# A change to a kernel

A Trainium2 kernel in raw Bass. Each change is traced through the code before it is run; then its result is given, and at the end why.

## The inputs

From the reference program:

~~~python
kernel_name = 'mk_decoder_preln_d4_seqx_r4_38baa7'
~~~

The reference program's inputs, by name, type and shape:

~~~text
x: float32 [16, 128, 256]
ctx_768: float32 [16, 128, 192]
L0_attn_Wq: float32 [256, 256]
L0_attn_bq: float32 [256]
L0_attn_Wk: float32 [256, 256]
L0_attn_bk: float32 [256]
L0_attn_Wv: float32 [256, 256]
L0_attn_bv: float32 [256]
L0_attn_Wo: float32 [256, 256]
L0_attn_bo: float32 [256]
L0_xattn_Wq: float32 [256, 256]
L0_xattn_bq: float32 [256]
L0_xattn_Wk: float32 [192, 256]
L0_xattn_bk: float32 [256]
L0_xattn_Wv: float32 [192, 256]
L0_xattn_bv: float32 [256]
L0_xattn_Wo: float32 [256, 256]
L0_xattn_bo: float32 [256]
L0_xattn_ln_gamma: float32 [256]
L0_xattn_ln_beta: float32 [256]
L0_ffn_Wr: float32 [256, 32]
L0_ffn_br: float32 [32]
L0_ffn_Wg_s: float32 [256, 128]
L0_ffn_bg_s: float32 [128]
L0_ffn_Wu_s: float32 [256, 128]
L0_ffn_bu_s: float32 [128]
L0_ffn_Wd_s: float32 [128, 256]
L0_ffn_bd_s: float32 [256]
L0_ffn_Wg: float32 [32, 256, 128]
L0_ffn_bg: float32 [32, 128]
L0_ffn_Wu: float32 [32, 256, 128]
L0_ffn_bu: float32 [32, 128]
L0_ffn_Wd: float32 [32, 128, 256]
L0_ffn_bd: float32 [32, 256]
L1_attn_W_q: float32 [256, 256]
L1_attn_W_k: float32 [256, 256]
L1_attn_W_v: float32 [256, 256]
L1_attn_W_o: float32 [256, 256]
L1_attn_centers: float32 [16, 64, 16]
L1_attn_log_scales: float32 [16, 64]
L1_attn_amplitudes: float32 [16, 64]
L1_xattn_Wq: float32 [256, 1024]
L1_xattn_Wk: float32 [192, 1024]
L1_xattn_Wv: float32 [192, 1024]
L1_xattn_Wo: float32 [1024, 256]
L1_xattn_bo: float32 [256]
L1_ffn_w_gate: float32 [1024, 256]
L1_ffn_w_up: float32 [1024, 256]
L1_ffn_w_down: float32 [256, 1024]
L2_attn_norm_w: float32 [256]
L2_attn_out_w_blk: float32 [256, 512]
L2_attn_out_b_blk: float32 [256]
L2_attn_f_in_w: float32 [1288, 256]
L2_attn_f_conv_w: float32 [768, 4]
L2_attn_f_conv_b: float32 [768]
L2_attn_f_dt_bias: float32 [8]
L2_attn_f_A_log: float32 [8]
L2_attn_f_D: float32 [8]
L2_attn_f_gnorm_w: float32 [512]
L2_attn_f_out_w: float32 [256, 512]
L2_attn_b_in_w: float32 [1288, 256]
L2_attn_b_conv_w: float32 [768, 4]
L2_attn_b_conv_b: float32 [768]
L2_attn_b_dt_bias: float32 [8]
L2_attn_b_A_log: float32 [8]
L2_attn_b_D: float32 [8]
L2_attn_b_gnorm_w: float32 [512]
L2_attn_b_out_w: float32 [256, 512]
L2_xattn_Wq: float32 [256, 512]
L2_xattn_Wk: float32 [192, 512]
L2_xattn_Wv: float32 [192, 512]
L2_xattn_Wout: float32 [512, 256]
L2_xattn_bout: float32 [256]
L2_ffn_Wg: float32 [256, 8]
L2_ffn_W1: float32 [8, 256, 512]
L2_ffn_W2: float32 [8, 512, 256]
L3_attn_proj_w: float32 [256, 256]
L3_attn_proj_b: float32 [256]
L3_attn_wq: float32 [16, 16, 16]
L3_attn_wk: float32 [16, 16, 16]
L3_xattn_Wq: float32 [256, 512]
L3_xattn_Wk: float32 [192, 512]
L3_xattn_Wv: float32 [192, 512]
L3_xattn_Wo: float32 [512, 256]
L3_xattn_bo: float32 [256]
L3_ffn_W_fc: float32 [1024, 256]
L3_ffn_b_fc: float32 [1024]
L3_ffn_A_fc: float32 [16, 256]
L3_ffn_B_fc: float32 [1024, 16]
L3_ffn_W_proj: float32 [256, 1024]
L3_ffn_b_proj: float32 [256]
L3_ffn_A_proj: float32 [16, 1024]
L3_ffn_B_proj: float32 [256, 16]
~~~

## The kernel

This version passes the check below. Parts that the changes do not touch are left out, as marked.

~~~python
from contextlib import ExitStack, contextmanager
import itertools
from itertools import count
import numpy as np
import concourse.bass as bass
from concourse import mybir
F32 = mybir.dt.float32
BF16 = mybir.dt.bfloat16
F32R = mybir.dt.float32r
I32 = mybir.dt.int32
ALU = mybir.AluOpType
ACT = mybir.ActivationFunctionType
AX = mybir.AxisListType
P = 128
BATCH, SEQ, DIM = 16, 128, 256
KD = DIM // P
CTX = 192
GROUP = 4
GROUPS = BATCH // GROUP
GT = GROUP * SEQ
TOKENS = BATCH * SEQ
PAD = 32
# ... lines 23 to 26 left out
def sl(i, n=P):
    return slice(i * n, (i + 1) * n)
# ... lines 29 to 31 left out
        self.turn = self.count = self.names = self.due = 0
        self.side, self.coming, self.issued, self.mine = "left", [], [0, 0], 1
# ... lines 34 to 37 left out
    k.turn = 1 - k.turn
# ... lines 39 to 93 left out
        self.engine, self.sem, self.count = engine, sem, 0
# ... lines 95 to 99 left out
    part = Part("load", "loaded")
    @part.sync
    def _(sp, s):
        for dst, src in pairs:
# ... lines 104 to 108 left out
    for dst, src in k.coming:
# ... lines 110 to 118 left out
    part = Part("land", "late")
    @part.sync
    def _(sp, s):
        for dst, src in late:
# ... lines 123 to 131 left out
def gemm_part(k, title, jobs, banks=range(8)):
    nc = k.nc
    B = len(banks)
    place, counts = [], {"act": 0, "dve": 0}
    for _, _, _, engine, _ in jobs:
        place.append((engine, counts[engine]))
        counts[engine] += 1
    part = Part(title, "product_ready act_took dve_took")
# ... lines 140 to 173 left out
def keep_warm(k, bank, count):
    ones = k.ones[:, :].bitcast(BF16)
    for _ in range(count):
        k.nc.tensor.matmul(bank.rearrange("p (a n) -> p a n", a=2), ones[:, 0:P], ones.unsqueeze(1).broadcast_to([P, 2, 2 * P]), start=True, stop=True)
# ... lines 178 to 203 left out
def feature_jobs(dst, weights, source, rows, width, bias=None, n0=0):
# ... lines 205 to 235 left out
def norm_part(k, g, dst, banks=(0, 1), all_tokens=None):
    nc = k.nc
    part = Part("norm", "step measured rooted normed turned")
# ... lines 239 to 276 left out
def norm_phase(k, g, dst, all_tokens=None):
    side_by_side(k, (norm_part(k, g, dst, all_tokens=all_tokens), 1))
def sb(k, stack, name, shape, dtype=F32):
    k.names += 1
    return stack.enter_context(k.nc.sbuf_tensor(f"{name}_{k.names}", shape, dtype, side=k.side))
# ... lines 282 to 284 left out
    k.side = {"left": "right", "right": "left"}[mine]
    yield
    k.side = mine
# ... lines 288 to 306 left out
def l0_attn(k):
# ... lines 308 to 310 left out
    with ExitStack() as stack:
# ... lines 312 to 318 left out
        side = sb(k, stack, "side", [P, 2])
# ... lines 320 to 388 left out
        with phase(k, "attention", names) as (block, s_):
# ... lines 390 to 399 left out
            def _(pe):
# ... lines 401 to 435 left out
                def turn(b, r):
# ... lines 437 to 462 left out
                for s in slots:
                    jobs = jobs_of(s)
                    coming, here, done = 0 <= s + 1 < BATCH, 0 <= s < BATCH, 0 <= s - 1 < BATCH
# ... lines 466 to 487 left out
            def _(dve):
                link = Link(dve, s_["step"])
                v_ = nc.vector
                def peak(b, r):
# ... lines 492 to 521 left out
                    v_.tensor_tensor(k.x[:, b, :], project_bank, k.x[:, b, :], ALU.add).then_inc(s_["added"], 1)
# ... lines 523 to 616 left out
                    nc.gpsimd.tensor_tensor(x, x, bo[:, :].unsqueeze(1).broadcast_to([P, GROUP, DIM]), ALU.add).then_inc(s_["biased"], 1)
# ... lines 618 to 631 left out
def cross_attention(k, layer, heads, wo_name, bo_name, kept=None, ternary_ahead=False):
# ... lines 633 to 638 left out
    with ExitStack() as stack:
# ... lines 640 to 659 left out
        peak, total, share = (sb(k, stack, f"attn_{m}", [P, 2, 2, 4]) for m in ("peak", "total", "share"))
# ... lines 661 to 667 left out
        def place(n):
# ... lines 669 to 694 left out
        with phase(k, "cross", names) as (block, s_):
# ... lines 696 to 711 left out
            def _(pe):
                done = {"double": 0, "project": 0, "xturn": 0}
# ... lines 714 to 772 left out
                def turn(n):
# ... lines 774 to 906 left out
                    v_.tensor_tensor(x, first_bank[:, 0:DIM], x, ALU.add).then_inc(s_["added"], 1)
# ... lines 908 to 1001 left out
                    nc.gpsimd.tensor_tensor(x, x, bo[:, :].unsqueeze(1).broadcast_to([P, GROUP, DIM]), ALU.add).then_inc(s_["biased"], 1)
# ... lines 1003 to 1017 left out
class Kept:
    JOBS = [(kind, g, i) for g in range(GROUPS) for kind in ("keys", "values") for i in range(2)]
    PIECES = 3 * len(JOBS)
    def __init__(self, k, stack, layer, ring):
        nc = k.nc
        self.k, self.layer, self.RING = k, layer, ring
        self.keys, self.values = (nc.dram_tensor(f"{layer}_{m}", (GROUPS, P, 4 * 512), F32, kind="Internal").ap().rearrange(
            "g p (a n) -> g p a n", a=4) for m in ("keys", "values"))
        self.made, self.took = (stack.enter_context(nc.semaphore(f"{layer}_{m}")) for m in ("made", "took"))
        self.stored = [stack.enter_context(nc.semaphore(f"{layer}_stored{r}")) for r in range(ring)]
# ... lines 1028 to 1040 left out
        job, part = divmod(number, 3)
# ... lines 1042 to 1063 left out
    def store(self, sp, job, staging):
        kind, g, i = self.JOBS[job]
        sp.wait_ge(self.took, job + 1)
        dst = (self.keys if kind == "keys" else self.values)[g][:, 2 * i:2 * i + 2, :]
# ... lines 1068 to 1080 left out
def l0_xattn(k):
# ... lines 1082 to 1085 left out
    with ExitStack() as stack:
# ... lines 1087 to 1092 left out
        side = sb(k, stack, "side", [P, 2])
# ... lines 1094 to 1123 left out
        def jobs_of(s):
            g, jj = group_of(s), step_of(s)
            first, second, late = (), (), []
            if in_group(g):
                if jj < 2:
                    first, second = ("qk", g, 2 * jj), ("qk", g, 2 * jj + 1)
                elif jj == 2:
                    first, second = ("v", g, 0), ("v", g, 1)
                else:
                    first, second = ("k", g, 0), ("k", g, 1)
# ... lines 1134 to 1158 left out
        with phase(k, "attention", names) as (block, s_):
# ... lines 1160 to 1168 left out
            def _(pe):
# ... lines 1170 to 1187 left out
                def make(job):
# ... lines 1189 to 1191 left out
                    if job_before(at) is not None:
                        by, done = taken_by[job_before(at)]
# ... lines 1194 to 1217 left out
                def turn(b, r):
# ... lines 1219 to 1242 left out
                for s in slots:
                    first, second, late = jobs_of(s)
                    coming, here, done = 0 <= s + 1 < BATCH, 0 <= s < BATCH, 0 <= s - 1 < BATCH
# ... lines 1246 to 1274 left out
            def _(dve):
                link = Link(dve, s_["step"])
                v_ = nc.vector
                def peak(b, r):
# ... lines 1279 to 1385 left out
                for s in slots:
                    first, second, late = jobs_of(s)
# ... lines 1388 to 1432 left out
            def _(act):
# ... lines 1434 to 1460 left out
                for s in slots:
                    first, second, late = jobs_of(s)
# ... lines 1463 to 1540 left out
def l0_ffn(k):
    nc = k.nc
    E, TOP, INNER = 32, 8, 128
# ... lines 1544 to 1546 left out
    FIRST = (0, 4, 12)
    CHUNKS = ((0,), (1, 2), (3,))
# ... lines 1549 to 1556 left out
    with ExitStack() as stack:
# ... lines 1558 to 1561 left out
        before = sb(k, stack, "before", [P, P])
# ... lines 1563 to 1565 left out
        first = a + b + [(before[:, :], k.w["before"]), (inner[0][:, :], k.w["inner4"]), (inner[1][:, :], k.w["inner8"]),
# ... lines 1567 to 1589 left out
        place = sb(k, stack, "place", [P, GROUP * TOP])
        index = sb(k, stack, "index", [P, FIRST[2], TOP], mybir.dt.uint32)
# ... lines 1592 to 1625 left out
        JOBS = (("x", 0, 0), ("x", 0, 1), ("route", 0), ("x", 1, 0), ("x", 1, 1), ("x", 2, 0), ("x", 2, 1),
# ... lines 1627 to 1666 left out
        with phase(k, "experts", names) as (block, s), ExitStack() as more:
# ... lines 1668 to 1674 left out
            def job_made(engine, job):
                engine.wait_ge(s["made"], JOBS.index(job) + 1)
# ... lines 1677 to 1700 left out
            def _(pool):
# ... lines 1702 to 1719 left out
                for g in range(2):
                    for u in range(BEGIN[g + 1] - 8, BEGIN[g + 1]):
                        written(pool, u)
                    for t in range(FIRST[g], FIRST[g] + SIZES[g]):
                        if t >= 2:
                            pool.wait_ge(s["combined"], t - 1)
                        for c in range(TOP):
                            pool.wait_ge(s["out_taken"], gather_at(g, TOP * (t - FIRST[g]) + c))
                            nc.gpsimd.indirect_dma_start(rows[:, TOP * (t % 2) + c, :], None, back_dram[g][:, :],
                                                         bass.IndirectOffsetOnAxis(index[:, t, c:c + 1], 0)).then_inc(k.gathered[t % 2], 16)
            @block.tensor
            def _(pe):
# ... lines 1732 to 1780 left out
                def turn(m):
# ... lines 1782 to 1905 left out
            def _(dve):
# ... lines 1907 to 1969 left out
                def rank(g):
# ... lines 1971 to 1992 left out
                    for half, chunk in enumerate(CHUNKS[g]):
# ... lines 1994 to 2000 left out
                        v.tensor_copy(index_of(sl(chunk, GROUP)).rearrange("p t c -> p (t c)"), place[:, :]).then_inc(s["indexed"], 1)
# ... lines 2002 to 2036 left out
                def combine(t, c):
# ... lines 2038 to 2040 left out
                    if c == TOP - 1:
                        last.then_inc(s["combined"], 1)
# ... lines 2043 to 2085 left out
def l2_ffn(k):
    nc = k.nc
    n = "L2_ffn_"
    E, INNER, TOP = 8, 512, TOKENS // 8
# ... lines 2090 to 2096 left out
    with ExitStack() as stack:
# ... lines 2098 to 2100 left out
        same, earlier, before, inner, order = (sb(k, stack, m, [P, P]) for m in ("same", "earlier", "before", "inner", "order"))
        starts = sb(k, stack, "starts", [P, TILES, E])
        constants = [(bits, "bits"), (same, "same"), (earlier, "earlier"), (before, "before"), (inner, "inner"), (order, "order")]
        kept = k.kept["L3_xattn"]
        first = a + kept.tables(stack) + [(dst[:], k.w[m]) for dst, m in constants] + [(starts[:, :, :], k.w["starts"])]
# ... lines 2106 to 2111 left out
        peak = sb(k, stack, "peak", [P, BATCH])
# ... lines 2113 to 2117 left out
        place = sb(k, stack, "place", [P, BATCH])
        index, share = k.place_back, k.share_back
# ... lines 2120 to 2156 left out
        with phase(k, "route", names) as (block, s), ExitStack() as more:
            for m in names2.split():
                s[m] = more.enter_context(nc.semaphore(f"experts_{m}"))
# ... lines 2160 to 2177 left out
            def _(pool):
                pool.wait_ge(s["normed"], BATCH)
                pool.wait_ge(s["indexed"], 1)
                for t in range(BATCH):
                    nc.gpsimd.indirect_dma_start(rows_dram[:, :], bass.IndirectOffsetOnAxis(index[:, t:t + 1], 0), rows[:, t, :], None).then_inc(k.scattered[3], 16)
                pool.wait_ge(k.scattered[3], 16 * BATCH)
            @block.tensor
            def _(pe):
# ... lines 2186 to 2230 left out
                def turn(i):
# ... lines 2232 to 2295 left out
            def _(dve):
# ... lines 2297 to 2313 left out
                v.tensor_tensor(by_token(probs), logits, to_all(peak), ALU.subtract).then_inc(s["shifted"], 1)
# ... lines 2315 to 2317 left out
                v.tensor_tensor(by_token(probs), by_token(probs), to_all(peak), ALU.mult).then_inc(s["divided"], 1)
# ... lines 2319 to 2345 left out
                v.tensor_tensor(by_token(mine), by_token(chosen), to_all(peak), ALU.is_equal).then_inc(s["marked"], 1)
# ... lines 2347 to 2358 left out
                v.tensor_copy(index[:, :], place[:, :]).then_inc(s["indexed"], 1)
# ... lines 2360 to 2386 left out
def l3_ffn(k):
# ... lines 2388 to 2396 left out
    with ExitStack() as stack:
# ... lines 2398 to 2426 left out
        with phase(k, "feed", names) as (block, s):
            @block.sync
            def _(sp):
                fetch_next(k, sp)
                for g in range(GROUPS):
                    for half in range(KD):
                        sp.wait_ge(s["added"], KD * g + half + 1)
                        sp.dma_start(out[:, sl(g, GROUP), sl(half)], k.x[:, sl(g, GROUP), sl(half)]).then_inc(s["stored"], 16)
                sp.wait_ge(s["stored"], 16 * GROUPS * KD)
            @block.tensor
            def _(pe):
# ... lines 2438 to 2443 left out
                def turn(g):
# ... lines 2445 to 2502 left out
                def back(g, half):
# ... lines 2504 to 2507 left out
                    else:
                        pe.wait_ge(s["added"], KD * (g - 1) + half + 1)
# ... lines 2510 to 2540 left out
            def _(dve):
# ... lines 2542 to 2544 left out
                def peak(which):
# ... lines 2546 to 2601 left out
                def add(g, half):
                    dve.wait_ge(s["backed"], KD * g + half + 1)
                    x = k.x[:, sl(g, GROUP), sl(half)]
                    v.tensor_tensor(x, k.ps[:, TURN[half], :].rearrange("p (j c) -> p j c", j=GROUP), x, ALU.add).then_inc(s["added"], 1)
# ... lines 2606 to 2701 left out
def l1_attn(k):
    nc = k.nc
    H, D, C = 16, 16, 64
    PAIRS, T, R = H // 2, 2, 4
# ... lines 2706 to 2708 left out
    with ExitStack() as stack:
# ... lines 2710 to 2725 left out
        TOP, LAST = 8, BATCH - GROUP
# ... lines 2727 to 2755 left out
        JOBS = [w for g in SLOTS for w in slot_work(g) if w[0] != "round"]
# ... lines 2757 to 2766 left out
        with phase(k, "affinity", names) as (block, s):
            def job_made(engine, job):
                engine.wait_ge(s["made"], JOBS.index(job) + 1)
            def job_taken(engine, job):
                for by in takers(job):
                    engine.wait_ge(s[f"{by}_took"], sum(by in takers(j) for j in JOBS[:JOBS.index(job) + 1]))
            def round_done(engine, name, work):
                engine.wait_ge(s[name], R * (ROUNDS.index(work) + 1))
            @block.sync
            def _(sp):
                for pairs, name in ((a, "wq_in"), (b, "wk_in"), (tables, "tables"), (c, "wv_in"), (d, "wo_in")):
                    for dst, src in pairs:
                        sp.dma_start(dst, src).then_inc(s[name], 16)
# ... lines 2780 to 2782 left out
            def _(pe):
# ... lines 2784 to 2791 left out
                def measure(work):
# ... lines 2793 to 2796 left out
                    pe.wait_ge(s["squared"], COPIES.index((kind, g, T - 1)) + 1)
# ... lines 2798 to 2885 left out
            def _(act):
                def raise_round(work):
                    _, kind, g, t = work
                    act.wait_ge(s["rounds"], ROUNDS.index(work) + 1)
                    if g:
                        job_made(act, ("pool", g - 1, GROUP - 1) if kind == "k" else ("mix", g - 1, T - 1))
                    for b in range(R):
                        p = R * t + b
                        if kind == "k":
                            done = nc.scalar.activation(near_k[:, p, :], k.ps[:, b, :], ACT.Exp)
                        else:
                            done = nc.scalar.activation(near_q[:, p, :], k.ps[:, b, :], ACT.Exp, bias=shift[:, p:p + 1], scale=scales[:, p:p + 1])
                        done.then_inc(s["exped"], 1)
# ... lines 2899 to 2932 left out
            def _(dve):
# ... lines 2934 to 3019 left out
                def combine(i, c):
# ... lines 3021 to 3024 left out
                    if c == TOP - 1:
                        last.then_inc(s["combined"], 1)
# ... lines 3027 to 3045 left out
                for g in SLOTS:
                    later = g + 2 if g + 2 in (0, 2, 3) else None
                    steps = [] if later is None else [norm, measure]
                    for work in slot_work(g):
# ... lines 3050 to 3053 left out
                        if work[0] == "round":
# ... lines 3055 to 3058 left out
                            if at == 2 * GROUP - 1:
                                dve.wait_ge(s["combined"], GROUP)
# ... lines 3061 to 3070 left out
            def _(pool):
# ... lines 3072 to 3075 left out
                for job in COPIES:
# ... lines 3077 to 3080 left out
                    for last in {3: (0, 1), 6: (2,), 7: (3,)}.get(COPIES.index(job), ()):
                        if last >= 2:
                            pool.wait_ge(s["combined"], last - 1)
# ... lines 3084 to 3086 left out
def l1_ffn(k):
# ... lines 3088 to 3090 left out
    CHUNK = 512
# ... lines 3092 to 3095 left out
    with ExitStack() as stack:
# ... lines 3097 to 3111 left out
        peak, inverse = sb(k, stack, "peak", [P, GROUP]), sb(k, stack, "inverse", [P, GROUP])
# ... lines 3113 to 3115 left out
        kept = k.kept["L2_xattn"]
# ... lines 3117 to 3134 left out
        JOBS = [job for slot in range(-1, GROUPS + 1) for job in jobs_of(slot)]
# ... lines 3136 to 3144 left out
        with phase(k, "ternary", names) as (block, s):
            def job_made(engine, job):
                engine.wait_ge(s["made"], JOBS.index(job) + 1)
            def job_taken(engine, job):
                by = TAKER[job[0]]
                engine.wait_ge(s[f"{by}_took"], sum(TAKER[j[0]] == by for j in JOBS[:JOBS.index(job) + 1]))
            @block.sync
            def _(sp):
                for dst, src in c:
                    sp.dma_start(dst, src).then_inc(s["late_down"], 16)
                for dst, src in kept_tables:
                    sp.dma_start(dst, src).then_inc(s["late_context"], 16)
# ... lines 3157 to 3161 left out
            def _(pe):
                def context(slot):
                    if slot == 0:
                        pe.wait_ge(s["late_context"], 16 * len(kept_tables))
                    for job in kept_in(slot):
                        if job == 4 * slot:
                            first = JOBS.index(jobs_of(slot)[0])
# ... lines 3169 to 3215 left out
                def unit(g, m):
# ... lines 3217 to 3224 left out
                    for i, (out, sem) in enumerate(((gate_bank(u), s["gated"]), (up_bank(u), s["upped"]))):
# ... lines 3226 to 3376 left out
def l2_attn(k):
# ... lines 3378 to 3381 left out
    JOBS = CH + M
# ... lines 3383 to 3385 left out
    FIRST = 6
    n = "L2_attn_"
    ways = "fb"
    with ExitStack() as stack:
# ... lines 3390 to 3502 left out
        with phase(k, "scan", names) as (block, s):
# ... lines 3504 to 3508 left out
            def _(pe):
# ... lines 3510 to 3580 left out
                def turn(u, j):
# ... lines 3582 to 3655 left out
            def _(act):
# ... lines 3657 to 3664 left out
                def start(u, m):
                    job = JOBS * u + ORDER.index(("channel", m))
# ... lines 3667 to 3684 left out
                def copy_gate(u, m):
                    job = JOBS * u + ORDER.index(("gate", m))
# ... lines 3687 to 3689 left out
                def take_gate(u, m):
                    job = JOBS * u + ORDER.index(("gate", m))
# ... lines 3692 to 3740 left out
            def _(pool):
                g_ = nc.gpsimd
                for u in range(-2, UNITS + 1):
# ... lines 3744 to 3750 left out
                    if g is not None:
# ... lines 3752 to 3758 left out
                        last.then_inc(s["biased"], 1)
# ... lines 3760 to 3774 left out
            def _(dve):
# ... lines 3776 to 3784 left out
                def tap(u, m):
                    dve.wait_ge(s["started"], CH * u + m + 1)
                    source = k.ps[:, 2 + (JOBS * u + ORDER.index(("channel", m))) % 3, :].rearrange("p (j t) -> p j t", j=GROUP)
# ... lines 3788 to 3810 left out
                def norm(g):
                    need(dve, "rooted", g)
                    need(dve, "biased", g)
# ... lines 3814 to 3862 left out
                def mean(u):
                    dve.wait_ge(s["square_sums"], u + 1)
                    need(dve, "added", GROUP * (u - 1))
# ... lines 3866 to 3868 left out
                def skip(u, m):
                    dve.wait_ge(s["mixed"], M * u + m + 1)
                    v.scalar_tensor_tensor(y[u % 2][:, m, :], conved[u % 2][:, m, :], small[way(u), "D"][:, m:m + 1],
                                           k.ps[:, 5 + (9 * u + 5 + m) % 2, :], ALU.mult, ALU.add).then_inc(s["skipped"], 1)
                def add(u, j):
                    if j == 0:
                        dve.wait_ge(s["scaled"], u + 1)
                        dve.wait_ge(s["biased"], u // 2 + 1)
                    dve.wait_ge(s["left"], GROUP * u + j + 1)
                    x = k.x[:, GROUP * (u // 2) + j, :]
                    v.scalar_tensor_tensor(x, k.ps[:, j % 2, 0:DIM], scale[u % 2][:, j:j + 1], x, ALU.mult, ALU.add).then_inc(s["added"], 1)
# ... lines 3880 to 3910 left out
def l3_attn(k):
    nc = k.nc
    H, D = 16, 16
    QT = TOKENS // P
    PAIRS, TILE = H // 2, P // 2
    Q_PARTS, K_PARTS, PLACES = (0, 0, 1), (0, 1, 0), (0, D, 2 * D + 2)
    DEEP = 3 * D + 2
    VW = D + 1
    CHUNK = 512
    CHUNKS = TOKENS // CHUNK
    n = "L3_attn_"
    parts_dram = nc.dram_tensor("parts", (4 * DIM, TOKENS), F32, kind="Internal").ap()
    zero_rows = nc.dram_tensor("zero_rows", (2 * TOKENS // DIM, DIM), F32, kind="Internal").ap()
    with ExitStack() as stack:
        wp, a = weights(k, stack, n + "proj_w", KD, DIM)
        wq, b = weights(k, stack, n + "wq", KD, P)
        wk, c = weights(k, stack, n + "wk", KD, P)
        bp, d = bias_columns(k, stack, n + "proj_b", KD)
        bp_all = sb(k, stack, "bp_all", [P, DIM])
        loads = a + b + c + d + [(bp_all[:, :], k.w[n + "proj_b_all"])]
        yield loads
        values = sb(k, stack, "values", [P, QT, H, VW])
# ... lines 3933 to 3956 stand in the diff
                    for r in range(4):
                        sp.wait_ge(k.wrote[r], 16 * len(range(r, k.tiles_back, 4)))
                    fetch_next(k, sp)
                    sp.dma_start(zero_rows[:, :], k.zeros[0:2 * TOKENS // DIM, :]).then_inc(s["zeroed_rows"], 16)
                    sp.wait_ge(s["zeroed_rows"], 16)
                    for line in lines:
                        sp.dma_start(queries[0][line, :].bitcast(F32), zero_rows.rearrange("(r a) n -> r (a n)", r=2)).then_inc(s["lined"], 16)
                    for g in range(GROUPS):
                        for side in range(2):
# ... lines 3966 to 3978 stand in the diff
                @block.tensor
                def _(pe):
                    def turn(g):
                        for j in range(GROUP):
                            pe.wait_ge(s["normed"], g * GROUP + j + 1)
                            if j == 0 and g >= 1:
                                pe.wait_ge(s["x_took"], KD * g)
# ... lines 3986 to 3998 left out
                    def qk(g):
                        for i, (w, m) in enumerate((w, m) for w in (wq, wk) for m in range(KD)):
# ... lines 4001 to 4003 left out
                            if g >= 1:
                                pe.wait_ge(s["second"], at - 2 * KD + 1)
                            nc.tensor.matmul(k.ps[:, 4 + i, :], w[:, m, :], flat[g % 2][:, m, :], start=True, stop=True).then_inc(s["qk_made"], 1)
                    turn(0)
                    for g in range(GROUPS):
                        project(g)
                        if g + 1 < GROUPS:
                            turn(g + 1)
                        qk(g)
                @block.vector
                def _(dve):
# ... lines 4015 to 4023 left out
                    def subtract(g, i):
                        at = 2 * KD * g + i
                        dve.wait_ge(s["first"], at + 1)
                        parts_free(dve, g)
                        v.tensor_tensor(parts[g % 2][:, 1, i, :], k.ps[:, 4 + i, :], parts[g % 2][:, 0, i, :].bitcast(F32),
                                        ALU.subtract).then_inc(s["second"], 1)
                    def combine(g):
# ... lines 4031 to 4033 left out
                        last.then_inc(s["combined"], 1)
                        dve.wait_ge(s["combined"], g + 1)
# ... lines 4036 to 4050 left out
                def _(act):
# ... lines 4052 to 4065 left out
                    def split(g, i):
# ... lines 4067 to 4069 left out
                        nc.scalar.activation(parts[g % 2][:, 0, i, :], k.ps[:, 4 + i, :], ACT.Copy).then_inc(s["first"], 1)
                    def key_lines(i):
                        for line in lines:
                            nc.scalar.activation(keys[i][line, :], values[line, :, :, :].rearrange("p t h v -> p (t h v)")[:, 0:TOKENS],
                                                 ACT.Copy).then_inc(s["key_lined"], 1)
# ... lines 4075 to 4090 left out
                    act.wait_ge(s["key_lined"], 4)
                @block.gpsimd
                def _(pool):
                    for r in range(4):
                        pool.wait_ge(k.wrote[r], 16 * len(range(r, k.tiles_back, 4)))
                    for t in range(BATCH):
                        nc.gpsimd.indirect_dma_start(expert_rows[:, t, :], None, k.expert_back[:, :],
                                                     bass.IndirectOffsetOnAxis(k.place_back[:, t:t + 1], 0)).then_inc(k.gathered[2 + t // GROUP], 16)
                    for g in range(GROUPS):
                        for part, ready in enumerate((s["first"], s["second"])):
                            pool.wait_ge(ready, 2 * KD * g + KD + 1)
                            first_pair(pool, g, 1, part, s[f"kept{g % 2}"])
                    for turn in range(2):
                        pool.wait_ge(s[f"kept{turn}"], KEPT * GROUPS // 2)
        RING, SPAN, LEAD = 16, 2 * QT, 48
        HALF = CHUNK // 2
        SB, PB = 3, 4
# ... lines 4108 to 4123 stand in the diff
            r = (n + LEAD) // SPAN - 1
            return r if (n + LEAD) % SPAN == i and 0 <= r < UNITS else None
        def ended_at(n, i):
            u = n // SPAN - 1
            return u if n % SPAN == i and 0 <= u < UNITS else None
        slot_of = {}
        for n_ in steps:
# ... lines 4131 to 4135 left out
        def bank(job):
            return k.ps[:, slot_of[job] % SB, :]
        names = ("loaded0 loaded1 pool_step cleared fetched probed maxed peaked parted rows_turned raised scored read mixed outed "
                 "unturned shared added value_made value_took biased")
        with phase(k, "heads", names) as (block, s):
            loaded = [s[f"loaded{i}"] for i in range(2)]
            def loads_of(pair):
# ... lines 4143 to 4148 stand in the diff
                    for a in range(2):
                        for side, (dst, order) in enumerate(((queries[pair % 2], Q_PARTS), (keys[pair % 2], K_PARTS))):
                            for place, part in zip(PLACES, order):
                                row0, to = (side * 2 + part) * DIM + (2 * pair + a) * D, TILE * a + place
                                sp.dma_start(dst[to:to + D, :].bitcast(F32), parts_dram[row0:row0 + D, :]).then_inc(loaded[pair % 2], 16)
                        to = TILE * a + 2 * D
                        sp.dma_start(queries[pair % 2][to:to + 2, :].bitcast(F32),
                                     zero_rows.rearrange("(r a) n -> r (a n)", r=2)).then_inc(loaded[pair % 2], 16)
            @block.tensor
            def _(pe):
                def slot_free(job):
                    if slot_of[job] >= SB:
                        pe.wait_ge(s["read"], slot_of[job] - SB + 1)
                    else:
                        pe.wait_ge(s["value_took"], QT // 2)
                def value(i):
                    if i >= SB:
                        pe.wait_ge(s["value_took"], i - SB + 1)
                    for o in range(2):
                        t = 2 * i + o
                        for kt in range(KD):
                            last = nc.tensor.matmul(k.ps[:, i % SB, sl(o, DIM)], xT[t // GROUP][:, kt, sl(t % GROUP)], wp[:, kt, :],
                                                    start=kt == 0, stop=kt == KD - 1)
                    last.then_inc(s["value_made"], 1)
                def score(n):
                    u, i = n // SPAN, n % SPAN
                    pair, c, kt, a = u // CHUNKS, u % CHUNKS, i // 2, i % 2
                    rows = slice(TILE * a, TILE * a + DEEP)
# ... lines 4177 to 4181 left out
                def probe(p):
                    pair, t, c, a = p // (CHUNKS * SPAN), p // 8 % QT, p // 2 % 4, p % 2
                    rows = slice(TILE * a, TILE * a + DEEP)
                    if p % (CHUNKS * SPAN) == 0:
# ... lines 4186 to 4193 left out
                def mix(m, half):
                    u, block = m // 8, 2 * (m % 8) + half
                    pe.wait_ge(s["read"], slot_of["score", 4 * m + 2 * half + 1] + 1)
                    if block == 0:
                        pe.wait_ge(s["fetched"], u // CHUNKS + 1)
                        if u >= 1:
                            pe.wait_ge(s["outed"], u)
                    for strip in range(4):
                        side, a = strip // 2, strip % 2
                        last = nc.tensor.matmul(mixed_bank[sl(strip, PAD), :], head_values[:, u // CHUNKS % 2, a, block, :],
                                                attn[:, (4 * m + 2 * half + a) % RING, sl(side, HALF)], start=block == 0, stop=block == QT - 1,
                                                skip_group_check=True)
                    if half == 1:
                        last.then_inc(s["mixed"], 1)
                def unturn(u):
                    pe.wait_ge(s["outed"], u + 1)
                    slot_free(("unturn", u))
# ... lines 4211 to 4225 stand in the diff
                            mix(n // 4 - 2, n % 4 // 2)
                        if ended_at(n + 1, UNTURN) is not None:
                            unturn(ended_at(n + 1, UNTURN))
                        if scored(n + 1):
                            score(n + 1)
            @block.vector
            def _(dve):
                v = nc.vector
                v.memset(head_values[:, :, :, :, :], 0.0).then_inc(s["cleared"], 1)
                def peak_of(p):
# ... lines 4236 to 4239 left out
                    v.tensor_reduce(peaks[:, r % 2, i // CHUNKS, :, i % CHUNKS], k.ps[:, at:at + 2, :], AX.X, ALU.max).then_inc(s["maxed"], 1)
                def peak_of_all(r):
                    dve.wait_ge(s["maxed"], 16 * (r + 1))
                    if r >= 2:
                        dve.wait_ge(s["parted"], r - 1)
                    v.tensor_reduce(peak[:, r % 2, :, :], peaks[:, r % 2, :, :, :], AX.X, ALU.max, negate=True).then_inc(s["peaked"], 1)
                def turn_rows(r):
                    dve.wait_ge(s["parted"], r + 1)
                    if r >= 2:
                        dve.wait_ge(s["raised"], 8 * (r - 1))
                    v.transpose(peak_rows[:, r % 2, :, :, :].rearrange("p b a c -> p (b a c)"),
                                peak_parts[:, r % 2, :, :, :].rearrange("p b a c -> p (b a c)")).then_inc(s["rows_turned"], 1)
                def divide(u):
                    dve.wait_ge(s["read"], slot_of["unturn", u] + 1)
                    if u >= 1:
                        dve.wait_ge(s["added"], 2 * u)
                    v.reciprocal(share[:, :, :].unsqueeze(3), unturned[:, :, :, D:VW]).then_inc(s["shared"], 1)
                for n in steps:
                    p = n + LEAD
# ... lines 4259 to 4268 left out
            def _(act):
# ... lines 4270 to 4274 left out
                def take_values(i):
                    act.wait_ge(s["value_made"], i + 1)
                    nc.scalar.activation(values[:, 2 * i:2 * i + 2, :, 0:D], k.ps[:, i % SB, :].rearrange("p (o h d) -> p o h d", o=2, d=D),
# ... lines 4278 to 4282 left out
                    nc.scalar.activation(output[:, :], mixed_bank, ACT.Copy).then_inc(s["outed"], 1)
                def take(u):
                    act.wait_ge(s["unturned"], u + 1)
                    if u >= 1:
                        act.wait_ge(s["added"], 2 * u)
                    nc.scalar.activation(unturned[:, :, :, :].rearrange("p b c w -> p (b c w)"), bank(("unturn", u))[:, 0:HALF],
# ... lines 4289 to 4294 stand in the diff
                    if scored(n):
                        exp(n)
                    if ended_at(n, OUT) is not None:
                        out(ended_at(n, OUT))
            @block.gpsimd
            def _(pool):
                link = Link(pool, s["pool_step"])
                g_ = nc.gpsimd
                done = {"fetched": 0, "parted": 0, "added": 0}
                def fetch(pair):
                    if pair == 0:
                        pool.wait_ge(s["cleared"], 1)
                    if pair >= 2:
                        pool.wait_ge(s["mixed"], 8 * CHUNKS * (pair - 1))
                    g_.tensor_copy(head_values[:, pair % 2, :, :, 0:VW],
                                   values[:, :, sl(pair, 2), :].rearrange("p t a v -> p a t v")).then_inc(s["fetched"], 1)
                    done["fetched"] += 1
                def part(r):
# ... lines 4313 to 4315 left out
                    m, out = peak[:, r % 2, :, :], peak_parts[:, r % 2, :, :, :]
                    link(g_.tensor_copy(out[:, :, :, 0].bitcast(F32R), m))
                    g_.tensor_tensor(out[:, :, :, 1], m, out[:, :, :, 0], ALU.subtract).then_inc(s["parted"], 1)
                    done["parted"] += 1
                def lay_rows(r):
                    pair, c = r // CHUNKS, r % CHUNKS
# ... lines 4322 to 4324 left out
                    for name, count in done.items():
                        if count:
                            pool.wait_ge(s[name], count)
                    for a in range(2):
                        row0 = TILE * a + 2 * D
                        rows = queries[pair % 2][row0:row0 + 2, sl(c, CHUNK)].rearrange("p (b q t) -> p b q t", b=4, q=4)
                        for quarter in range(4):
                            g_.tensor_copy(rows[:, :, quarter, :], peak_rows[PAD * quarter:PAD * quarter + 2, r % 2, :, a, :]).then_inc(s["raised"], 1)
                    pool.wait_ge(s["raised"], 8 * (r + 1))
                def add(u):
                    pair, c = u // CHUNKS, u % CHUNKS
                    pool.wait_ge(s["shared"], u + 1)
                    if u >= 1:
                        pool.wait_ge(s["added"], 2 * u)
                    g_.tensor_tensor(fresh[:, :, :, :], unturned[:, :, :, 0:D], share[:, :, :].unsqueeze(3).broadcast_to([P, 2, 4, D]),
                                     ALU.mult).then_inc(s["added"], 1)
                    pool.wait_ge(s["added"], 2 * u + 1)
                    for b in range(2):
                        x = k.x[:, 4 * c + b:4 * c + b + 3:2, sl(pair, 2 * D)].rearrange("p s (a d) -> p s a d", a=2)
                        last = g_.tensor_tensor(x, x, fresh[:, b, :, :].rearrange("p (s a) d -> p s a d", s=2), ALU.add)
                    last.then_inc(s["added"], 1)
                    done["added"] += 2
                def add_bias(i):
                    pool.wait_ge(s["value_took"], i + 1)
                    whole = values[:, 2 * i:2 * i + 2, :, 0:D]
# ... lines 4350 to 4361 stand in the diff
                        lay_rows(row_at(n, RAISE))
                    if n > 0 and n % (CHUNKS * SPAN) == CHUNKS * SPAN - 16 and n // (CHUNKS * SPAN) + 1 < PAIRS:
                        fetch(n // (CHUNKS * SPAN) + 1)
                    if ended_at(n, DIVIDE) is not None:
                        add(ended_at(n, DIVIDE))
def lay_out_rest(i, w):
    n = "L0_xattn_"
# ... lines 4369 to 4426 left out
    for number, d in enumerate("fb"):
# ... lines 4428 to 4432 left out
        w[m + "D"] = columns(np.repeat(i[m + "D"], 64))
# ... lines 4434 to 4442 left out
def layers(k):
# ... lines 4444 to 4448 left out
    for i, stage in enumerate(stages):
# ... lines 4450 to 4457 left out
        k.side = ("left", "right")[i % 2]
        next(stage, None)
def first_loads(k):
    w = k.w
    x = w["x"].rearrange("b t d -> t b d")
    with phase(k, "load", "loaded") as (block, s):
        @block.sync
        def _(sp):
            first = [(k.x[:, 0:GROUP, :], x[:, 0:GROUP, :]), (k.ident[:, :], w["ident"]), (k.ones[:, :], w["ones"])]
            for dst, src in first:
                sp.dma_start(dst, src).then_inc(s["loaded"], 16)
# ... lines 4469 to 4471 left out
            sp.wait_ge(s["loaded"], 16 * len(first))
def build(nc, w, out):
    with ExitStack() as stack:
# ... lines 4475 to 4477 left out
        k.ps = stack.enter_context(nc.psum_tensor("ps", [P, 8, 512], F32))
# ... lines 4479 to 4481 left out
        k.routed = [nc.dram_tensor(f"routed_rows{g}", (t * P, DIM), F32, kind="Internal").ap() for g, t in enumerate((63, 95, 63))]
        k.zeroed = stack.enter_context(nc.semaphore("zeroed"))
        k.scattered = [stack.enter_context(nc.semaphore(f"scattered{g}")) for g in range(4)]
        k.scan = {m: stack.enter_context(nc.semaphore(f"scan_{m}")) for m in (
            "high_x low_x gate_read took_raw normed_x pool_step weighted mixed skipped multiplied squared square_sums meant scaled left added".split())}
        k.kept = {layer: Kept(k, stack, layer, ring) for layer, ring in (("L2_xattn", 2), ("L3_xattn", 4))}
        k.gathered = [stack.enter_context(nc.semaphore(f"gathered{r}")) for r in range(6)]
# ... lines 4489 to 4491 left out
        k.ones = sb(k, stack, "ones", [P, P])
        k.stats = sb(k, stack, "stats", [P, GROUP, 6])
        k.moments = sb(k, stack, "moments", [P, GROUP, 2])
        k.rstd = sb(k, stack, "rstd", [P, GROUP])
        k.last_index = sb(k, stack, "last_index", [P, GROUP, 8], mybir.dt.uint32)
        k.last_share = sb(k, stack, "last_share", [P, GROUP, 8])
# ... lines 4498 to 4503 stand in the diff
def pad_heads(a, axis):
    a = np.moveaxis(a, axis, -1)
    b = np.zeros(a.shape[:-1] + (16, PAD), a.dtype)
    b[..., :16] = a.reshape(a.shape[:-1] + (16, 16))
    return np.ascontiguousarray(np.moveaxis(b.reshape(a.shape[:-1] + (16 * PAD,)), -1, axis))
def columns(b):
# ... lines 4510 to 4514 left out
def wo_order(a, heads, width):
    per = P // width
    order = [(u // per * 4 + i) * per + u % per for u in range(heads // 4) for i in range(4)]
    return a.reshape(heads, width, -1)[order].reshape(heads * width, -1)
# ... lines 4519 to 4530 left out
    w["side"] = np.tile(np.repeat(np.eye(2, dtype=np.float32), 16, axis=0), (4, 1))
# ... lines 4532 to 4548 left out
~~~

## The check

Each version is built for the chip and then run in the instruction-level simulator with its race detector on. The run must end, and the outputs must be finite and agree with the reference within bounds. A version can fail by a data race, a semaphore race, a deadlock, NaN or inf, wrong values, a read of memory that it has not written, or a refusal by the build. The simulator fills memory that was never written with NaN and refuses most reads of bytes that still belong to an earlier tile.

## Change 1, to the kernel above

~~~diff
--- before.py
+++ after.py
@@ -3933,24 +3933,28 @@
         queries = [sb(k, stack, f"queries{i}", [P, TOKENS], F32R) for i in range(2)]
         keys = [sb(k, stack, f"keys{i}", [P, TOKENS], F32R) for i in range(2)]
         xT = [k.xT, *(sb(k, stack, f"xT{i}", [P, KD, GT]) for i in range(1, GROUPS))]
+        head_values = sb(k, stack, "head_values", [P, 2, 2, QT, PAD])
+        peaks = sb(k, stack, "peaks", [P, 2, 4, 2, CHUNKS])
+        peak = sb(k, stack, "peak", [P, 2, 4, 2])
+        peak_parts, peak_rows = (sb(k, stack, m, [P, 2, 4, 2, PAD]) for m in ("peak_parts", "peak_rows"))
         with ExitStack() as inner:
             flat = [sb(k, inner, f"flat{i}", [P, KD, GT]) for i in range(2)]
             parts = [sb(k, inner, f"parts{i}", [P, 2, 2 * KD, GT], F32R) for i in range(2)]
             expert_rows = sb(k, inner, "expert_rows", [P, BATCH, DIM])
             names = ("step measured rooted normed xturned x_took flat_made flat_took qk_made "
-                     "first second stored0 stored1 kept0 kept1 lined key_lined zeroed_rows combined")
-            STORED, KEPT = 16 * (4 + 6), 16 * 6
+                     "first second asked0 asked1 kept0 kept1 lined key_lined zeroed_rows combined")
+            STORED, KEPT = 16 * 4, 16 * 3
             lines = [slice(TILE * a + 2 * D, TILE * a + 2 * D + 2) for a in range(2)]
             with phase(k, "split", names) as (block, s):
                 def first_pair(engine, g, side, part, done):
                     dst, order = ((queries[0], Q_PARTS), (keys[0], K_PARTS))[side]
                     for place in (at for at, kind in zip(PLACES, order) if kind == part):
-                        for a in range(2):
-                            to = TILE * a + place
-                            engine.dma_start(dst[to:to + D, sl(g, GT)].bitcast(F32), parts[g % 2][sl(a, D), part, side * KD, :].bitcast(F32)).then_inc(done, 16)
+                        heads = dst[:, sl(g, GT)].bitcast(F32).rearrange("(a p) n -> a p n", a=2)[:, place:place + D, :]
+                        engine.dma_start(heads, parts[g % 2][0:2 * D, part, side * KD, :].bitcast(F32)).then_inc(done, 16)
                 def parts_free(engine, g):
                     if g >= 2:
-                        engine.wait_ge(s[f"stored{g % 2}"], STORED * (g // 2))
+                        engine.wait_ge(k.parts_stored[g % 2], STORED * (g // 2))
+                        engine.wait_ge(s[f"asked{g % 2}"], KEPT * (g // 2))
                         engine.wait_ge(s[f"kept{g % 2}"], KEPT * (g // 2))
                 @block.sync
                 def _(sp):
@@ -3966,13 +3970,13 @@
                             for part, ready in enumerate((s["first"], s["second"])):
                                 sp.wait_ge(ready, 2 * KD * g + KD * side + 1)
                                 if side == 0:
-                                    first_pair(sp, g, side, part, s[f"stored{g % 2}"])
+                                    first_pair(sp, g, side, part, s[f"asked{g % 2}"])
                                 sp.wait_ge(ready, 2 * KD * g + KD * side + KD)
                                 row0 = (side * 2 + part) * DIM
                                 sp.dma_start(parts_dram[row0:row0 + DIM, sl(g, GT)].rearrange("(m p) n -> p m n", p=P),
-                                             parts[g % 2][:, part, sl(side, KD), :].bitcast(F32)).then_inc(s[f"stored{g % 2}"], 16)
+                                             parts[g % 2][:, part, sl(side, KD), :].bitcast(F32)).then_inc(k.parts_stored[g % 2], 16)
                     for turn in range(2):
-                        sp.wait_ge(s[f"stored{turn}"], STORED * GROUPS // 2)
+                        sp.wait_ge(s[f"asked{turn}"], KEPT * GROUPS // 2)
                     sp.wait_ge(s["lined"], 16 * 2)
                 def rows_of_x(g, j):
                     return k.x[:, g * GROUP + j, :]
@@ -4108,16 +4112,13 @@
         UNITS = PAIRS * CHUNKS
         TOTAL = UNITS * SPAN
         attn = sb(k, stack, "attn", [P, RING, CHUNK])
-        head_values = sb(k, stack, "head_values", [P, 2, 2, QT, PAD])
-        peaks = sb(k, stack, "peaks", [P, 2, 4, 2, CHUNKS])
-        peak = sb(k, stack, "peak", [P, 2, 4, 2])
-        peak_parts, peak_rows = (sb(k, stack, m, [P, 2, 4, 2, PAD]) for m in ("peak_parts", "peak_rows"))
         output = sb(k, stack, "output", [P, HALF])
         unturned, fresh = sb(k, stack, "unturned", [P, 2, 4, PAD]), sb(k, stack, "fresh", [P, 2, 4, D])
         share = sb(k, stack, "share", [P, 2, 4])
         mixed_bank = k.ps[:, 7, 0:HALF]
         steps = range(-LEAD, TOTAL + SPAN)
         OUT, UNTURN, DIVIDE, TURN, RAISE = 6, 15, 24, 5, 8
+        VALUE_AT = range(-LEAD, 0, LEAD // (QT // 2))
         def scored(n):
             return 0 <= n < TOTAL
         def row_at(n, i):
@@ -4143,6 +4144,8 @@
                 return 16 * 14 * ((pair + 1) // 2)
             @block.sync
             def _(sp):
+                for turn in range(2):
+                    sp.wait_ge(k.parts_stored[turn], STORED * GROUPS // 2)
                 for pair in range(1, PAIRS):
                     if pair >= 2:
                         sp.wait_ge(s["scored"], CHUNKS * SPAN * (pair - 1))
@@ -4211,15 +4214,15 @@
                     for b in range(2):
                         last = nc.tensor.transpose(bank(("unturn", u))[:, sl(b)], output[:, sl(b)], k.ident[:, :])
                     last.then_inc(s["unturned"], 1)
-                for i in range(4):
-                    value(i)
                 for n in steps:
-                    if n < 16 - LEAD and n % 4 == 0:
-                        value(4 + (n + LEAD) // 4)
                     if n % 2 == 0:
                         for p in (n + LEAD, n + LEAD + 1):
                             if p < TOTAL:
                                 probe(p)
+                        if n in VALUE_AT:
+                            value(VALUE_AT.index(n))
+                        elif 0 <= n < 8:
+                            keep_warm(k, k.ps[:, 7, :], 1)
                         if scored(n):
                             score(n)
                         if scored(4 * (n // 4 - 2)):
@@ -4289,6 +4292,8 @@
                                          ACT.Copy).then_inc(s["read"], 1)
                 for i in range(QT // 2):
                     take_values(i)
+                for turn in range(2):
+                    act.wait_ge(k.parts_stored[turn], STORED * GROUPS // 2)
                 for n in steps:
                     if ended_at(n, UNTURN) is not None:
                         take(ended_at(n, UNTURN))
@@ -4350,12 +4355,13 @@
                     g_.tensor_tensor(whole, whole, bp_all[:, :].rearrange("p (h d) -> p h d", d=D).unsqueeze(1).broadcast_to([P, 2, H, D]),
                                      ALU.add).then_inc(s["biased"], 1)
                 landed(k, pool)
-                for i in range(QT // 2):
-                    add_bias(i)
-                pool.wait_ge(s["biased"], QT // 2)
                 link(g_.memset(peak_parts[:, :, :, :, :], 0.0))
-                fetch(0)
                 for n in steps:
+                    if n in VALUE_AT:
+                        add_bias(VALUE_AT.index(n))
+                    if n == 0:
+                        pool.wait_ge(s["biased"], QT // 2)
+                        fetch(0)
                     if n + LEAD < TOTAL and (n + LEAD) % SPAN == SPAN - 1:
                         part((n + LEAD) // SPAN)
                     if row_at(n, RAISE) is not None:
@@ -4498,6 +4504,7 @@
         k.place_back = sb(k, stack, "place_back", [P, BATCH], mybir.dt.uint32)
         k.share_back = sb(k, stack, "share_back", [P, BATCH])
         k.wrote = [stack.enter_context(nc.semaphore(f"wrote{r}")) for r in range(4)]
+        k.parts_stored = [stack.enter_context(nc.semaphore(f"parts_stored{r}")) for r in range(2)]
         k.loaded = [stack.enter_context(nc.semaphore(f"tables_loaded{i}")) for i in range(2)]
         k.out = out
         layers(k)
~~~

### Trace

1. The diff, hunk by hunk.
- Hunk 1 allocates `head_values`, `peaks`, `peak`, `peak_parts` and `peak_rows` before `inner`. `stored0/1` become `asked0/1`. STORED goes 160 to 64 and KEPT 96 to 48. `first_pair` issues one DMA over both heads. `parts_free` gains a wait.
- Hunk 2: SP's first pairs count on `asked`, its DRAM stores on `k.parts_stored`, and the end of split waits for `asked` in place of `stored`.
- Hunk 3 removes the old allocations and adds `VALUE_AT`.
- Hunks 4 and 6: SP and Activation wait for `parts_stored` in the heads phase.
- Hunk 5: PE values are spread over the lead, with `keep_warm` into bank 7.
- Hunk 7: `add_bias` and `fetch(0)` move into Pool's loop.
- Hunk 8: two kernel-long semaphores.

2. Counts in split. Q_PARTS is (0,0,1), so part 0 has places 0 and 16 and part 1 has place 34: three DMAs per g, 48, which is KEPT. K_PARTS (0,1,0) also gives three, on `kept`. Stores are 2 sides x 2 parts = 4 per g, 64, which is STORED. Each parity serves two groups, so the finals are 96 and 128. `KEPT * GROUPS // 2` = 96 and `STORED * GROUPS // 2` = 128 agree.

3. Can g=2 increments satisfy the g=2 free wait? `parts_free(.., 2)` wants 64, 48 and 48. SP issues a g=2 DMA only after `first` has g=2's count. The printed DVE `subtract` waits for `first` of g=2 before its own `parts_free`. Activation's matching lines in `split` are left out; if it waits there as its role requires, every g=0 increment has landed before a g=2 DMA exists. The structure is unchanged from the old `stored`, apart from the split into two counters, each waited in full.

4. The new `first_pair` destination. `dst[:, ...]` is [128, 512]; `"(a p) n -> a p n"` with a=2 gives [2, 64, 512]; slicing gives [2, 16, 512] at partitions place..place+15 and 64+place..64+place+15. The source is parts[0:32], [32, 512], row 16a+p. In flat order element (a,p,n) meets source row 16a+p, exactly what the two old DMAs did. For place 34 the rows are 34..49 and 98..113, clear of the zero lines 32..33 and 96..97.

5. Is that pattern legal? Its dim 1 steps whole partitions on an SBUF side. The Trainium skill's DMA page says such a pattern builds and runs, but on silicon the partition comes from dim 0 only and later steps run inside the row. On the chip this would put rows 1..15 of each head elsewhere. The check, however, is the build plus the simulator. The skill's SBUF page describes flat `partition * row + element` indexing as reading such a step as a move to another partition. No printed line says which reading the simulator takes. The 3-D against 2-D shape is a second uncertainty: both sides hold 16384 elements, and whether the build compares shapes or counts is not shown. This place stays open, as the largest risk.

6. Lifetime of `parts` after split. SP leaves split with DRAM stores possibly still reading `parts`. The inner stack is then freed, and `attn`, `output`, `unturned`, `fresh` and `share` can cover it. What writes them first?
- `attn`, `output` and `unturned` are written by Activation, after its two `parts_stored` waits at 128.
- `share` is written by DVE, behind `read` for the unturn, which follows Activation.
- `fresh` is written by Pool, behind `shared`.
The buffers written early (memsets of `head_values` and `peak_parts`, then `peaks`, `peak`, `peak_rows`) now lie outside `inner`. That is the reason for hunk 1, and it covers all five.

7. DRAM reads of `parts_dram`. Pairs 1..7 are loaded by SP after its waits for 128 on both semaphores. Pair 0 uses `queries[0]` from `asked` and `keys[0]` from `kept`, both waited in split. No load reads an unlanded row.

8. PE values. LEAD // 8 = 6, so VALUE_AT is -48, -42, .., -6: eight entries, all even, hence all reached inside `n % 2 == 0`. Value 3 at n=-30 waits for `value_took` 1, and Activation runs `take_values(0..7)` with nothing else in front. Score 0 at n=0 waits for `value_took` 8, and value 7 was issued at -6. Do probes collide with banks 0..2? SB is 3 and PB is 4, leaving 3..6 for probes; the exact `at` line is left out but unchanged.

9. Circular waits. Pool at n=-48+6i waits for value i, which PE issues after probes 6i and 6i+1. Pool's `part(0)` comes at n=-17 and needs peaked 1, after p=31; `add_bias(5)` before it needs value 5 at PE n=-18, just after probes 30 and 31. DVE reaches `turn_rows(0)` at n=-11, wanting parted 1, which Pool gives without `add_bias(6)` at -12. `add_bias(6)` needs PE past probe 37. While DVE waits at -11 it has already handled the earlier probe pairs, and parted arrives from Pool's -17, so nothing circles. `lay_rows(0)` at -8 needs `rows_turned` 1 and comes before `add_bias(7)` at -6. PE's value 7 follows probes 42 and 43, which need only DVE.

10. `fetch(0)` at n=0. Biased reaches 8 after -6, and `pool.wait_ge(s["biased"], QT // 2)` stands right before it. `mix(0, 0)` at n=8 waits for `fetched` 1. In `lay_rows(0)` `done["fetched"]` is 0 and is skipped; nothing there reads `head_values`. `fetch(1)` comes at n=496.

11. Bank 7. `keep_warm` runs at n=0, 2, 4, 6. `mix` needs `4 * (n // 4 - 2)` >= 0, so n >= 8. Its first matmuls have `start=block == 0`, one per 32-partition strip, so each quadrant is overwritten. Both writers are PE, in order, and no reader touches bank 7 before `mixed`. Operands are bf16 views of written `k.ones`, 2 x 256 = 512 columns, one bank.

12. Space. Split grows by 8192+256+64+2x2048 = 12608 B. Visible there: inner 57344, queries and keys 32768, xT 12288 plus 4096, values 17408, x 16384, about 5 KiB of weights: near 158000 B with the growth. The next stage's tables are not printed, so the total cannot be formed. Semaphores: two added for the whole kernel.

13. Weighing. Counts, buffer lifetimes, value interleave, Pool order and bank 7 all close. The riskiest access is the two-level partition destination in `first_pair`. If row steps are kept inside the partition, queries and keys hold unwritten rows and the failure is a bad read; if shapes are compared, the build refuses. Under flat addressing it writes the same bytes as before, and SP's final `asked` wait at 96 closes it. The forecast leans to a pass under the simulator, with that doubt kept in the number.

Verdict before the run: it passes the check (chance of passing: 60 in 100).

### Result

The version was refused by the build.

~~~text
AssertionError: Cannot rearrange SBTensorHandle or PSumTensorHandle across different partitions
  line 4465, in layers: next(stage, None)
  line 3959, in l3_attn: @block.sync
  line 3973, in _: first_pair(sp, g, side, part, s[f"asked{g % 2}"])
  line 3952, in first_pair: heads = dst[:, sl(g, GT)].bitcast(F32).rearrange("(a p) n -> a p n", a=2)[:, place:place + D, :]
~~~

## Trying a fix

Step 5 of the trace left this place open: `first_pair` calls `rearrange("(a p) n -> a p n", a=2)` on `dst`, an SBUF tensor, and the build refuses a split of its partitions. A repair names each head's 16 rows by a slice, so three places need six DMAs, and KEPT has to be 96.

~~~diff
--- before.py
+++ after.py
@@ -3944,5 +3944,5 @@
             names = ("step measured rooted normed xturned x_took flat_made flat_took qk_made "
                      "first second asked0 asked1 kept0 kept1 lined key_lined zeroed_rows combined")
-            STORED, KEPT = 16 * 4, 16 * 3
+            STORED, KEPT = 16 * 4, 16 * 6
             lines = [slice(TILE * a + 2 * D, TILE * a + 2 * D + 2) for a in range(2)]
             with phase(k, "split", names) as (block, s):
@@ -3950,6 +3950,7 @@
                     dst, order = ((queries[0], Q_PARTS), (keys[0], K_PARTS))[side]
                     for place in (at for at, kind in zip(PLACES, order) if kind == part):
-                        heads = dst[:, sl(g, GT)].bitcast(F32).rearrange("(a p) n -> a p n", a=2)[:, place:place + D, :]
-                        engine.dma_start(heads, parts[g % 2][0:2 * D, part, side * KD, :].bitcast(F32)).then_inc(done, 16)
+                        for a in range(2):
+                            to = TILE * a + place
+                            engine.dma_start(dst[to:to + D, sl(g, GT)].bitcast(F32), parts[g % 2][sl(a, D), part, side * KD, :].bitcast(F32)).then_inc(done, 16)
                 def parts_free(engine, g):
                     if g >= 2:
~~~

Each head's rows are again a plain partition slice, the form that built before. Each parity serves two groups, so `asked` and `kept` end at 192, which is `KEPT * GROUPS // 2`, while `parts_stored` still ends at 128. The deferred stores, the moved buffers and the spread values stay. What remains is what the refusal hid: `parts` read after its phase, and the new order of values and probes, neither of them yet run. Chance of passing: 80 in 100.

The patched version failed with a data race.

~~~text
RaceCondition: Serialization hazard (Pool instruction with Q7 core 2 writing SBUF partitions 32-47 then Pool instruction with Q7 core 0 writing SBUF partitions 32-47): the earlier instruction is Pool instruction #815 and engine Pool is only synchronized with Pool instructions through #814 when the current instruction issues; two Q7 cores both reading, or both writing, the same 16 SBUF partitions at the same time can corrupt data and hang the Pool engine (seen on trn2 hardware). Make the Pool engine wait for the earlier instruction's completion before it issues the current one.
Earlier instruction:
[cut]
~~~

### A second try, on top of the first

The refusal is gone, and a second fault that it hid now shows. Pool instruction #815 writes partitions 32-47 on core 2, so it starts at partition 0; the current one writes them on core 0, so it starts at partition 32, as the first copies of `lay_rows` do with `row0 = TILE * a + 2 * D`. The new loop runs `part(0)` at n=-17, `add_bias(6)` at -12 and `lay_rows(0)` at -8. `lay_rows` waits for the counts in `done`, where `parted` covers Pool through likely #814, but `biased` is not in it, so #815 is likely `add_bias(6)`. Hunk 7 set this off: before, all eight bias adds were waited for ahead of the loop. The repair has to make Pool wait for every bias add issued before it lays rows. Entering `biased` in `done` supplies this and keeps the adds spread.

~~~diff
--- before.py
+++ after.py
@@ -4307,5 +4307,5 @@
                 link = Link(pool, s["pool_step"])
                 g_ = nc.gpsimd
-                done = {"fetched": 0, "parted": 0, "added": 0}
+                done = {"fetched": 0, "parted": 0, "added": 0, "biased": 0}
                 def fetch(pair):
                     if pair == 0:
@@ -4356,4 +4356,5 @@
                     g_.tensor_tensor(whole, whole, bp_all[:, :].rearrange("p (h d) -> p h d", d=D).unsqueeze(1).broadcast_to([P, 2, H, D]),
                                      ALU.add).then_inc(s["biased"], 1)
+                    done["biased"] += 1
                 landed(k, pool)
                 link(g_.memset(peak_parts[:, :, :, :, :], 0.0))
~~~

At n=-8 seven adds, 0 to 6, have been issued, so `lay_rows(0)` waits for `biased` 7, all from Pool's own earlier instructions, and no cycle can form. `add_bias(7)` at -6 comes after the wait for `raised` 8, so the reverse order is closed too, and `fetch(0)` keeps its wait for 8. Later rounds find 8 already reached. The build and the space total have passed; the rest of the heads phase after this point has not been run yet. Chance of passing: 86 in 100.

The patched version passed the check.

The run confirms both repairs for the check: plain head slices build, and the wait for `biased` removes the reported race. It was not run on a chip. The last patch cures that fault; Pool waits only for bias adds already issued, so the spread values stay. The first try gives up the single DMA over both heads. `add_bias(7)` needed no mending, and no run tested the other hunks alone. That #815 is `add_bias(6)` and that the wait for `parted` reaches #814 was read from the order of the code, since the message is cut and lines of `lay_rows` are left out. The last run supports it, because the added wait is for the bias adds, and `add_bias(6)` is the only one of them between `part(0)` and `lay_rows(0)`.

## Why change 1 failed

The builder sets the first rule: the partition dimension of a view of an `SBTensorHandle` or `PSumTensorHandle` may not be split by `rearrange`. It stops there, before the slice and before the DMA is formed. Until the change, a Python loop took one plain partition range per head.

The second rule is about Pool. The Trainium skill's GPSIMD page says that consecutive Pool instructions are no barrier between the Q7 cores. The cores are counted from the operand's start partition, so two instructions that start at different partitions can put two cores on the same 16 partitions, even when they touch different tensors. Where both read or both write them, a wait for the earlier instruction's completion or an explicit drain is then needed, and a wait for some other Pool instruction before it does not give that.

Until the change, `pool.wait_ge(s["biased"], QT // 2)` stood ahead of the loop and gave it to every later `lay_rows`. Moved to n=0, it came too late for `lay_rows(0)`.

On a chip. The build refuses this version, so no program exists and nothing reaches a chip.

The trace in hindsight. Step 5 reached the deciding line and left it open. It said of the pattern that it "builds and runs", leaning on the Trainium skill's DMA page, and asked only which address reading the simulator takes and whether 3-D and 2-D shapes are compared. It never asked whether `rearrange` itself accepts a split of dim 0 on an SBUF tensor. The printed code gave a hint: the rearranges of SBUF and PSUM tensors that are shown, such as `"p t a v -> p a t v"` and `"p (j c) -> p j c"`, keep `p` whole and first. The splits of a leading dimension, such as `"(m p) n -> p m n"` on `parts_dram`, are on DRAM.

Steps 9 and 10 missed the second fault. Step 9 placed `add_bias(6)` at -12 and `lay_rows(0)` at -8, but looked only for circular waits. Step 10 looked into `done` and asked only about data, not about which Pool instructions were still unfinished. Step 13 then counted the Pool order as closed. Step 10 also has a wrong number, without bearing on the result: CHUNKS * SPAN is 4 * 32 = 128, so `fetch(1)` comes at n = 112, not 496. The patched version passed once both places were mended.

To carry over. When several DMAs are merged into one through a rearranged view, check which memory the view belongs to: this builder refuses a rearrange that splits the partition dimension of a raw SBUF or PSUM tensor (`SBTensorHandle` or `PSumTensorHandle`), while the same split on a DRAM tensor builds. When Pool work is moved past a wait, check each later Pool instruction that starts at another partition. Where two different cores would both read, or both write, the same 16 partitions, it must wait for the moved work too, even where no data is shared.
